# A change to a kernel

A Trainium2 kernel in Tile for eight cores. Each change is traced through the code before it is run; then its result is given, and at the end why.

## The inputs

From the reference program:

~~~python
kernel_name = 'mk_seq_postln_d1_jaxref_r8_38e36b'
~~~

The reference program's inputs, by name, type and shape, before any split over the cores:

~~~text
L0_attn_x: bfloat16 [32, 256, 128]
L0_attn_in_proj_w: bfloat16 [512, 128]
L0_attn_in_proj_b: bfloat16 [512]
L0_attn_conv_w: bfloat16 [256, 1, 4]
L0_attn_conv_b: bfloat16 [256]
L0_attn_A_log: bfloat16 [256, 16]
L0_attn_B_param: bfloat16 [256, 16]
L0_attn_C_param: bfloat16 [256, 16]
L0_attn_log_dt: bfloat16 [256]
L0_attn_out_proj_w: bfloat16 [128, 256]
L0_attn_out_proj_b: bfloat16 [128]
L0_ffn_shared_w1: bfloat16 [256, 128]
L0_ffn_shared_w2: bfloat16 [128, 256]
L0_ffn_expert_w1: bfloat16 [8, 256, 128]
L0_ffn_expert_w2: bfloat16 [8, 128, 256]
L0_ffn_router_w: bfloat16 [8, 128]
L0_ffn_ln_gamma: bfloat16 [128]
L0_ffn_ln_beta: bfloat16 [128]
~~~

## The kernel

This version passes the check below. Parts that the changes do not touch are left out, as marked.

~~~python
import concourse.bass as bass
from concourse import mybir
from concourse.libnrt import PhysicalAddress, get_dma_mask_from_physical, logical_to_physical_core_id
from concourse.masks import make_identity
BF = mybir.dt.bfloat16
F32 = mybir.dt.float32
ALU = mybir.AluOpType
ACTF = mybir.ActivationFunctionType
AX = mybir.AxisListType.X
PSUM = bass.MemoryType.PSUM
SHARD = ("core_a", "core_b", "hbm")
EPS = 1e-5
def input_shard_spec():
    return {
        "L0_attn_x": (SHARD, None, None),
        "L0_attn_A_log": (SHARD, None),
        "L0_attn_B_param": (SHARD, None),
        "L0_attn_C_param": (SHARD, None),
        "L0_attn_log_dt": (SHARD,),
        "L0_ffn_expert_w1": (SHARD, None, None),
        "L0_ffn_expert_w2": (SHARD, None, None),
    }
def kernel(tc, ins, outs):
    nc = tc.nc
    with (
        tc.sbuf_pool(name="cst", bufs=1) as cp,
        tc.sbuf_pool(name="wk", bufs=2) as wk,
        tc.tile_pool(name="psz", bufs=3, space=PSUM) as psz,
        tc.tile_pool(name="psa", bufs=2, space=PSUM) as psa,
        tc.tile_pool(name="psm", bufs=2, space=PSUM) as psm,
        tc.manual_schedule(),
        nc.allow_non_contiguous_dma(reason="small parameter vectors, toeplitz reads"),
    ):
        _body(tc, nc, ins, outs[0], cp, wk, psz, psa, psm)
def _body(tc, nc, ins, out, cp, wk, psz, psa, psm):
    A = {k.replace("L0_attn_", "").replace("L0_ffn_", ""): v for k, v in ins.items()}
    def sb(shape, dt, name):
        return cp.tile(shape, dt, name=name)
    EWall = sb([128, 8, 4, 128], BF, "EWall")
    U = [sb([128, 1024], BF, f"U{c}") for c in range(2)]
# ... lines 41 to 51 left out
    wq = sb([128, 2, 4, 128], BF, "wq")
# ... lines 53 to 57 left out
    ident = sb([128, 128], BF, "ident")
# ... lines 59 to 63 left out
    tri = sb([128, 64], BF, "tri")
# ... lines 65 to 74 left out
    C = [dict() for _ in chunks]
    H = [dict(), dict()]
    ph, phw = {}, {}
    def evac(b, eng):
        (nc.scalar.copy if eng == "act" else nc.vector.tensor_copy)(
            hc[:, 2 * b:2 * b + 2].rearrange("p t d -> p (t d)"), prv[b][:])
    def stats_act(b):
        for t in range(2):
            sq = wk.tile([128, 128], BF, name="sqa", tag="sqa")
            nc.scalar.activation(sq[:], prv[b][:, 128 * t:128 * t + 128], ACTF.Square, scale=128 ** -0.5,
                                 accum_out=mv[:, 2 * b + t:2 * b + t + 1])
    E1 = EPS * EPS / (1 + EPS)
    def stats(b):
        for t in range(2):
            sq = wk.tile([128, 128], BF, name="sq", tag="sq")
            p = hc[:, 2 * b + t, :]
            nc.vector.tensor_tensor_reduce(sq[:], p, p, 1.0 / 128, 0.0, ALU.mult, ALU.add, mv[:, 2 * b + t:2 * b + t + 1])
    def spow(b, nb):
        r = slice(2 * b, 2 * b + 2 * nb)
        nc.gpsimd.tensor_scalar(s[:, r], mv[:, r], E1, None, ALU.add)
        nc.gpsimd.tensor_tensor(s[:, r], s[:, r], mhalf[:, 0:2 * nb], ALU.pow)
    def s1pow():
        nc.gpsimd.tensor_scalar(s1[:], mv[:], EPS, None, ALU.add)
        nc.gpsimd.tensor_tensor(s1[:], s1[:], mhalf[:], ALU.pow)
    dgs = {}
    def ln1_dg(b):
        for t in (2 * b, 2 * b + 1):
            dgs[t] = wk.tile([128, 128], BF, name="dg", tag="dg", bufs=8)
            nc.vector.tensor_scalar(dgs[t][:], ident[:], s[:, t:t + 1], None, ALU.mult)
    def ln1_mm(b):
        if b == 1:
            t_ = [psm.tile([128, 128], F32, name="ph", tag="m"), psa.tile([128, 128], F32, name="ph", tag="r", bufs=2)]
            ph[b] = [x[:] for x in t_]
        else:
            t_ = psm.tile([128, 2, 128], F32, name="ph", tag="m")
            ph[b] = [t_[:, 0, :], t_[:, 1, :]]
            phw[b] = t_[:].rearrange("p t k -> p (t k)")
        for i in range(2):
            nc.tensor.matmul(ph[b][i], hc[:, 2 * b + i, :], dgs[2 * b + i][:], start=True, stop=True)
    hT = [sb([128, 512], BF, f"hT{h}") for h in range(2)]
    def ln1_hT(b, eng):
        dst = hT[b // 2][:, 256 * (b % 2):256 * (b % 2) + 256]
        for d, src in [(dst, phw[b])] if b in phw else [(dst[:, 128 * i:128 * i + 128], ph[b][i]) for i in range(2)]:
            if eng == "act":
                nc.scalar.activation(d, src, ACTF.Identity, bias=gbf[:, 1:2], scale=gbf[:, 0:1])
            else:
                nc.vector.tensor_scalar(d, src, gbf[:, 0:1], gbf[:, 1:2], ALU.mult, ALU.add)
    def logits(h):
        d = H[h]
        d["pl"] = psm.tile([128, 4, 8], F32, name="pl", tag="m")
        for t in range(4):
            nc.tensor.matmul(d["pl"][:, t, :], hT[h][:, t * 128:(t + 1) * 128], rwT[:], start=True, stop=True)
    def route_a(h):
        d = H[h]
        lm = sb([128, 4], F32, f"lm{h}")
        nc.vector.tensor_reduce(lm[:], d["pl"][:], AX, ALU.max)
        nc.vector.tensor_tensor(dl[:, 4 * h:4 * h + 4], d["pl"][:], lm[:].unsqueeze(2).broadcast_to([128, 4, 8]), ALU.subtract)
    def route_b(h):
        d = H[h]
        vv = sb([128, 4, 8], F32, f"vv{h}")
        d["v"] = sb([128, 4], BF, f"v{h}")
        nc.vector.scalar_tensor_tensor(vv[:], dl[:, 4 * h:4 * h + 4], 0.0, vidx[:], ALU.is_ge, ALU.mult)
        nc.vector.tensor_reduce(d["v"][:], vv[:], AX, ALU.max)
    def spread_mm(h):
        d = H[h]
        if h == 0:
            d["pv"] = [psa.tile([128, 256], F32, name="pv", tag="r", bufs=2), psz.tile([128, 256], F32, name="pv", tag="z")]
        else:
            d["pv"] = [psm.tile([128, 256], F32, name="pv", tag="m") for _ in range(2)]
        for t in range(4):
            nc.tensor.matmul(d["pv"][t // 2][:, (t % 2) * 128:(t % 2) * 128 + 128],
                             d["v"][:, t:t + 1].broadcast_to([128, 128]), ident[:], start=True, stop=True)
    vb = [sb([128, 512], BF, f"vb{h}") for h in range(2)]
    def spread(h, engs="da"):
        for i in range(2):
            (nc.vector.tensor_copy if engs[i] == "d" else nc.scalar.copy)(vb[h][:, 256 * i:256 * i + 256],
                                                                         H[h]["pv"][i][:])
# ... lines 152 to 159 left out
    def gate_a():
        nc.scalar.activation(th[:], dl[:], ACTF.Tanh, scale=-0.5)
        nc.gpsimd.tensor_scalar(den[:], th[:], 1.0, None, ALU.add)
        nc.gpsimd.tensor_scalar(th[:], th[:], -1.0, 1.0, ALU.mult, ALU.add)
    def gate_b():
        nc.vector.reciprocal(den[:], den[:])
        nc.gpsimd.tensor_tensor(th[:], th[:], den[:], ALU.mult)
    def gate_c():
        nc.vector.tensor_reduce(gs[:], th[:], AX, ALU.add)
        nc.gpsimd.tensor_tensor(xg[:], gs[:], s1[:], ALU.mult)
        for t in range(8):
            nc.gpsimd.tensor_scalar(x1g[:, t, :], hc[:, t, :], xg[:, t:t + 1], None, ALU.mult)
            if t == 3:
                nc.gpsimd.tensor_tensor(ge[:], gs[:], gs[:], ALU.mult)
                nc.gpsimd.tensor_scalar(ge[:], ge[:], EPS, None, ALU.mult)
    def mix(h, ts):
        for t in ts:
            nc.vector.scalar_tensor_tensor(sx[:, 4 * h + t, :], H[h]["pS"][:, t, :], gs[:, 4 * h + t:4 * h + t + 1],
                                           x1g[:, 4 * h + t, :], ALU.mult, ALU.add)
    def mix_mm(c):
        b0, nb = chunks[c]
        if c == 2:
            for t in range(2):
                nc.tensor.matmul(C[c]["pRt"][t][:], ident[:], sx[:, 2 * b0 + t, :], start=False, stop=False)
            return
        nc.tensor.matmul(C[c]["pR"][:].rearrange("p t k -> p (t k)"), ident[:],
                         sx[:, 2 * b0:2 * b0 + 2 * nb].rearrange("p t k -> p (t k)"), start=False, stop=False)
    def final_a(c):
# ... lines 188 to 199 left out
        nc.gpsimd.tensor_tensor(d["rs"][:], d["rs"][:], mhalf[:, 0:n], ALU.pow)
    def final_b(c, t, eng):
        d = C[c]
        if eng == "act":
            nc.scalar.mul(d["OUT"][:, t, :], d["pR"][:, t, :], d["rs"][:, t:t + 1])
        else:
            nc.vector.tensor_scalar(d["OUT"][:, t, :], d["pR"][:, t, :], d["rs"][:, t:t + 1], None, ALU.mult)
    def final_last():
# ... lines 208 to 219 left out
        nc.scalar.mul(d["OUT"][:, 0, :], d["pRt"][0][:], sd[:, 0:1])
        nc.vector.tensor_scalar(d["OUT"][:, 1, :], d["pRt"][1][:], sd[:, 1:2], None, ALU.mult)
    ov = out.rearrange("(r b) (p t) d -> b p r (t d)", b=4, t=2)
    def send(c, i):
# ... lines 224 to 226 left out
        for arm in tc.SwitchCoreId([mybir.EngineType.Pool, mybir.EngineType.SP]):
            rank = arm.logical % 8
            phys = [logical_to_physical_core_id(arm.logical - rank + r, arm.node_id_4) for r in range(8)]
            if rank:
                to = PhysicalAddress.from_phys(phys[0], node_id=arm.node_id_4)
                co.remote_dma(got[:, rank], src, remote_sem=co.sems[b], pid=to.pnc, routing_id=to.rid,
                              dma_engine_mask=get_dma_mask_from_physical(arm.pa.phys, phys[0]))
            else:
                if b == 0:
                    co.wait_entry_barrier(synchronizes=[OUTg[0][:]])
                inc = sum(bin(get_dma_mask_from_physical(phys[r], phys[0])).count("1") for r in range(1, 8))
                nc.sync.dma_start(out=ov[b][:, 0], in_=src)
                co.wait_inc(co.sems[b], inc, acquire=[OUTg[b][:]])
                nc.sync.dma_start(out=ov[b][:, 1:8], in_=got[:, 1:8])
    if True:
# ... lines 242 to 245 left out
        nc.gpsimd.dma_start(out=ldt[:], in_=A["log_dt"].rearrange("(h g r) -> g r h", h=2, g=4))
        def kload(eng, i, name):
            src = A[name].rearrange("(h g r) n -> g r h n", h=2, g=4)
            eng.dma_start(out=kpar[:, i, :].rearrange("g (r h n) -> g r h n", r=4, h=2), in_=src)
        kload(nc.scalar, 0, "A_log")
        nc.scalar.dma_start(out=cw[:].rearrange("p c t -> p (c t)"),
                            in_=A["conv_w"].rearrange("(p c) o t -> p (c o t)", c=2))
        nc.sync.dma_start(out=wx[:, 0].rearrange("p c k -> p (c k)"),
                            in_=ipw[0:256, :].rearrange("(p c) k -> p (c k)", c=2))
        make_identity(nc, ident[:])
        nc.gpsimd.iota(tau[:], [[1, 64]], base=0, channel_multiplier=0, allow_small_or_imprecise_dtypes=True)
        nc.gpsimd.memset(xT[:, :, 0:3], 0.0)
        cctx = tc.collective(replica_groups=[list(range(8))], sems=5,
                             shared_outs=[EWall[:], U[0][:], U[1][:], Yr[0][:], Yr[1][:]])
        with cctx as cc:
            nc.sync.dma_start(out=ib[:], in_=A["in_proj_b"][0:256].rearrange("(p c) -> p c", c=2))
# ... lines 262 to 269 left out
            nc.vector.tensor_copy(kpar[:, 3, :].rearrange("g (c n) -> g c n", n=16),
                                  ldt[:].unsqueeze(2).broadcast_to([4, 8, 16]))
            opb = sb([128, 8, 4, 32], BF, "opb")
            b2 = sb([128, 8], F32, "b2")
            nc.sync.dma_start(out=wx[:, 1], in_=ipw[256:512, :].rearrange("(c p) k -> p c k", c=2))
            for o, (n1, n2) in enumerate((("expert_w1", "expert_w2"), ("shared_w1", "shared_w2"))):
                w1 = A[n1]
                w2 = A[n2]
                if o == 0:
                    w1 = w1.rearrange("e f d -> (e f) d")
                    w2 = w2.rearrange("e f d -> (e f) d")
                nc.sync.dma_start(out=wq[:, o, 0:2, :], in_=w1.rearrange("(h p) d -> p h d", h=2))
                nc.sync.dma_start(out=wq[:, o, 2:4, :].rearrange("p h d -> p (h d)"), in_=w2[:, :])
                if o == 0:
                    nc.sync.dma_start(out=opw[:], in_=A["out_proj_w"][:, :])
# ... lines 285 to 291 left out
            def warmup(n, cols=512):
                pwm = psa.tile([128, 512], F32, name="pwm", tag="r", bufs=2)
                for _ in range(n):
                    nc.tensor.matmul(pwm[:, 0:cols], warm[:, 0:128], warm[:, 0:cols], start=True, stop=True)
            warmup(32, 96)
            kp2 = psm.tile([128, 4, 4], BF, name="kp2", tag="m")
            for i in (0, 3):
                nc.tensor.transpose(kp2[:, i, :], kpar[:, i, :], ident[0:4, 0:4])
            rate = sb([128, 4], F32, "rate")
            edt = sb([128, 4], F32, "edt")
            wgt = sb([128, 4], F32, "wgt")
            idh = ident[:].rearrange("p (r h a) -> p h r a", r=8, h=2)
            idm = sb([128, 2, 64], BF, "idm")
            nc.gpsimd.tensor_copy(idm[:].rearrange("p h (r a) -> p h r a", r=8), idh)
            kps = sb([128, 4, 4], F32, "kps")
            nc.vector.tensor_reduce(hm2[:], kmask[:].rearrange("p r h -> p h r"), AX, ALU.add)
            nc.vector.tensor_copy(kps[:, 0::3, :], kp2[:, 0::3, :])
            nc.vector.tensor_tensor(rate[:], kps[:, 0, :], kps[:, 3, :], ALU.add)
            nc.scalar.activation(rate[:], rate[:], ACTF.Exp)
            nc.scalar.activation(edt[:], kps[:, 3, :], ACTF.Exp)
            kE = sb([128, 4, 256], BF, "kE")
            kF = sb([128, 4, 64], F32, "kF")
            kx = sb([128, 4, 4], F32, "kx")
            nc.gpsimd.tensor_tensor(kF[:], rate[:].unsqueeze(2).broadcast_to([128, 4, 64]),
                                    tau[:].unsqueeze(1).broadcast_to([128, 4, 64]), ALU.mult)
            tdum = sb([1, 1], BF, "tdum")
            cwF = sb([128, 2, 4], F32, "cwF")
            diag = sb([128, 2, 4, 128], BF, "diag")
            nc.vector.tensor_copy(cwF[:], cw[:])
            def diags(ct):
                for k in range(4):
                    nc.vector.tensor_scalar(diag[:, ct, k], ident[:], cwF[:, ct, k:k + 1], None, ALU.mult)
            diags(0)
            cwf = sb([128, 2, 4], F32, "cwf")
            bu = sb([128, 2], F32, "bu")
            pc = sb([128, 2, 3], F32, "pc")
            nc.gpsimd.tensor_tensor(cwf[:], cw[:], ib[:].unsqueeze(2).broadcast_to([128, 2, 4]), ALU.mult)
            nc.gpsimd.tensor_copy(pc[:, :, 2:3], cwf[:, :, 0:1])
            nc.gpsimd.tensor_tensor(pc[:, :, 1:2], cwf[:, :, 0:1], cwf[:, :, 1:2], ALU.add)
            nc.gpsimd.tensor_tensor(pc[:, :, 0:1], pc[:, :, 1:2], cwf[:, :, 2:3], ALU.add)
            nc.gpsimd.tensor_tensor(bu[:], pc[:, :, 0], cwf[:, :, 3], ALU.add)
            nc.gpsimd.tensor_tensor(bu[:], bu[:], cb[:], ALU.add)
            nc.gpsimd.memset(tri[:], 1.0)
            for h in range(2):
                nc.gpsimd.affine_select(out=tri[64 * h:64 * h + 64], in_=tri[64 * h:64 * h + 64], pattern=[[1, 64]],
                                        base=-63, channel_multiplier=1, compare_op=ALU.is_ge, fill=0.0)
            nc.gpsimd.memset(onesm[:], 1.0 / 128)
            nc.gpsimd.memset(mhalf[:], -0.5)
            nc.gpsimd.memset(e1c[:], E1)
            WT = sb([128, 2, 4, 128], BF, "WT")
            W2T = sb([128, 8, 4, 8], BF, "W2T")
            pws = {}
            def wtap(ct):
                pws[ct] = (psm.tile([128, 2, 128], F32, name="pw", tag="m"),
                           psa.tile([128, 2, 128], F32, name="pw", tag="r", bufs=2))
                for i in range(2):
                    nc.tensor.matmul(pws[ct][i][:], wx[:, 0, ct, :], diag[:, ct, 2 * i:2 * i + 2], start=True, stop=True)
            def wcopy(ct):
                for i in range(2):
                    nc.vector.tensor_copy(WT[:, ct, 2 * i:2 * i + 2], pws[ct][i][:])
            pxs = {}
            def xtrans(bp):
                px = pxs[bp] = psz.tile([128, 2, 2, 128], BF, name="px", tag="z")
                for b in range(2):
                    for tt in range(2):
                        nc.tensor.transpose(px[:, b, tt, :], xs[:, 2 * bp + b, tt, :], ident[:])
            def xcopy(bp, eng):
                (nc.scalar.copy if eng == "act" else nc.vector.tensor_copy)(xT[:, 2 * bp:2 * bp + 2, 3:259].rearrange("k b (p t) -> k b p t", t=2),
                                      pxs[bp][:].rearrange("k b t p -> k b p t"))
            xtrans(0)
            warmup(1)
            xcopy(0, "act")
            for j, c in enumerate((64.0, 128.0, 192.0, -63.0)):
                nc.scalar.activation(kx[:, j], rate[:], ACTF.Exp, scale=c)
            nc.scalar.activation(kF[:], kF[:], ACTF.Exp)
            nc.scalar.activation(tdum[:], ones1[:], ACTF.Silu)
            nc.gpsimd.tensor_copy(kE[:, :, 0:64], kF[:])
            for j in range(3):
                nc.gpsimd.tensor_tensor(kE[:, :, 64 * j + 64:64 * j + 128], kF[:],
                                        kx[:, j].unsqueeze(2).broadcast_to([128, 4, 64]), ALU.mult)
            wtap(0)
            xtrans(1)
            wcopy(0)
            xcopy(1, "dve")
            diags(1)
            sc = sb([128, 2, 3], F32, "sc")
            hs = sb([128, 2, 3], F32, "hs")
            nhs = sb([128, 2, 3], F32, "nhs")
            EW = sb([128, 2, 4, 128], BF, "EW")
            qa = [sb([128, 4, 128], BF, f"qa{o}") for o in range(2)]
            qb = [sb([128, 4, 128], BF, f"qb{o}") for o in range(2)]
            def quant1a(o):
                nc.vector.tensor_reduce(sc[:, o, 0:2], wq[:, o, 0:2, :], AX, ALU.add, apply_absolute_value=True)
            def quant1b(o):
                nc.vector.tensor_reduce(sc[:, o, 2:3], wq[:, o, 2:4, :].rearrange("p h d -> p (h d)"), AX, ALU.add,
                                        apply_absolute_value=True)
            def quant2(o):
                nc.vector.tensor_scalar(sc[:, o, 0:2], sc[:, o, 0:2], 1.0 / 128, EPS, ALU.mult, ALU.max)
                nc.vector.tensor_scalar(sc[:, o, 2:3], sc[:, o, 2:3], 1.0 / 256, EPS, ALU.mult, ALU.max)
                nc.vector.tensor_scalar(hs[:, o], sc[:, o], 0.5, None, ALU.mult)
                nc.vector.tensor_scalar(nhs[:, o], sc[:, o], -0.5, None, ALU.mult)
            def quant3(o, j, eng=None):
                lo, hi = ((0, 1), (1, 2), (2, 4))[j]
                for q_, thr, op in ((qa, hs, ALU.is_gt), (qb, nhs, ALU.is_lt)):
                    e = nc.vector if q_ is qa else nc.gpsimd
                    if eng in (None, e):
                        e.tensor_scalar(q_[o][:, lo:hi, :], wq[:, o, lo:hi, :], thr[:, o, j:j + 1], sc[:, o, j:j + 1],
                                        op, ALU.mult)
            def quant4(o):
                nc.vector.tensor_tensor(qa[o][:], qa[o][:], qb[o][:], ALU.subtract)
            cen = sb([128, 128], BF, "cen")
            nc.gpsimd.tensor_tensor(cen[:], ident[:], onesm[:], ALU.subtract)
            def quant_t(o):
                pe = psm.tile([128, 4, 128], F32, name="pe", tag="m")
                for j in range(4):
                    nc.tensor.matmul(pe[:, j, :], qa[o][:, j, :], ident[:] if j < 2 else cen[:], start=True, stop=True)
                nc.scalar.copy(EW[:, o], pe[:])
            u = [sb([128, 4, 256], BF, f"u{c}") for c in range(2)]
            T = [sb([128, 8, 256], BF, f"T{q}") for q in range(2)]
            pTs = {}
            def kmm(q, rgs):
                for rg in rgs:
                    pool, tag = ((psa, "r"), (psm, "m"))[rg // 2]
                    pT = pTs[q, rg] = pool.tile([128, 2, 256], F32, name="pT", tag=tag, bufs=2)
                    for ii in range(2):
                        g = 2 * q + ii
                        nc.tensor.matmul(pT[:, ii, :], klhs[32 * rg:32 * rg + 32, g].rearrange("p h s -> p (h s)"),
                                         kE[32 * rg:32 * rg + 32, g, :], start=True, stop=True, tile_position=(32 * rg, 0))
            def kev(q, rg, eng):
                if eng == "act":
                    nc.scalar.copy(T[q][:, rg::4, :], pTs[q, rg][:])
                else:
                    nc.vector.tensor_copy(T[q][:, rg::4, :], pTs[q, rg][:])
            def kmaskT(q):
                nc.gpsimd.tensor_tensor(T[q][:, :, 0:64], T[q][:, :, 0:64], tri[:].unsqueeze(1).broadcast_to([128, 8, 64]),
                                        ALU.mult)
            def upart(ct, bp):
                pu = psz.tile([128, 2, 256], F32, name="pu", tag="z")
                for k in range(4):
                    nc.tensor.matmul(pu[:], WT[:, ct, k, :], xT[:, bp * 2:bp * 2 + 2, k:k + 256], start=(k == 0),
                                     stop=(k == 3))
                nc.vector.tensor_tensor(pu[:, :, 0:3], pu[:, :, 0:3], pc[:, ct, :].unsqueeze(1).broadcast_to([128, 2, 3]),
                                        ALU.subtract)
                nc.scalar.activation(u[ct][:, bp * 2:bp * 2 + 2, ::-1], pu[:], ACTF.Silu, bias=bu[:, ct:ct + 1])
            def usend(ct):
                return cc.remote_dma_broadcast_einops(
                    U[ct][:], u[ct][:].rearrange("p b t -> p (b t)"),
                    remote_sem=cc.sems[ct], rearrange="R (S a) f -> S (R a) f", sizes={"a": 16})
            klhs = sb([128, 4, 2, 64], BF, "klhs")
            upart(0, 0)
            upart(0, 1)
            kp3 = psm.tile([128, 2, 4], BF, name="kp3", tag="m")
            for i in (1, 2):
                nc.tensor.transpose(kp3[:, i - 1, :], kpar[:, i, :], ident[0:4, 0:4])
            wtap(1)
            wcopy(1)
            nc.vector.tensor_tensor(wgt[:], edt[:], kp3[:, 0, :], ALU.mult)
            nc.vector.tensor_tensor(wgt[:], wgt[:], kp3[:, 1, :], ALU.mult)
            nc.vector.tensor_tensor(wgt[:], wgt[:], kx[:, 3], ALU.mult)
            wm = sb([128, 4, 2], F32, "wm")
            nc.vector.tensor_tensor(wm[:], wgt[:].unsqueeze(2).broadcast_to([128, 4, 2]),
                                    hm2[:].unsqueeze(1).broadcast_to([128, 4, 2]), ALU.mult)
            uinc = [usend(0)]
            nc.vector.tensor_tensor(klhs[:], kF[:].unsqueeze(2).broadcast_to([128, 4, 2, 64]),
                                    wm[:].unsqueeze(3).broadcast_to([128, 4, 2, 64]), ALU.mult)
            nc.gpsimd.tensor_copy(b2[:], ibr[:])
            for b in range(2):
                nc.gpsimd.tensor_copy(opb[:, :, b].rearrange("o i (j r) -> o i j r", j=4),
                                      opw[:].rearrange("o (r i j) -> o i j r", r=8, i=8))
            nc.gpsimd.tensor_copy(opb[:, :, 2:4], opb[:, :, 0:2])
            pw2 = psm.tile([128, 2, 128], BF, name="pw2", tag="m")
            for ct in range(2):
                nc.tensor.transpose(pw2[:, ct, :], wx[:, 1, ct, :], ident[:])
            nc.scalar.copy(W2T[:].rearrange("k i j r -> k r i j"),
                           pw2[:].rearrange("k c (r i j) -> k (c r) i j", r=4, i=8))
            quant1a(0)
            upart(1, 0)
            quant1b(0)
            upart(1, 1)
            uinc.append(usend(1))
            quant2(0)
            quant3(0, 0, nc.gpsimd)
            kmm(0, range(4))
            kev(0, 0, "dve")
            kev(0, 1, "act")
            kev(0, 2, "dve")
            kev(0, 3, "act")
            kmm(1, range(4))
            kev(1, 0, "dve")
            kev(1, 1, "act")
            kmaskT(0)
            kev(1, 2, "dve")
            kev(1, 3, "act")
            nc.gpsimd.iota(vidx[:], [[0, 4], [-1, 8]], base=8, channel_multiplier=0, allow_small_or_imprecise_dtypes=True)
            gate2 = [sb([128, 2, 2, 256], BF, f"gate2{i}") for i in range(2)]
            pgs = {}
            def gates_mm(q, h, pool, tag):
                pg = pgs[q, h] = pool.tile([128, 2, 256], F32, name="pg", tag=tag)
                for ii in range(2):
                    i = 4 * h + 2 * q + ii
                    for b in range(4):
                        nc.tensor.matmul(pg[32 * b:32 * b + 32, ii, :], W2T[:, i].rearrange("k j r -> k (j r)"),
                                         xT[:, b, 3:259], start=True, stop=True, tile_position=(0, 32 * b))
            def gates_act(q, h):
                for ii in range(2):
                    i = 4 * h + 2 * q + ii
                    nc.scalar.activation(gate2[q][:, h, ii], pgs[q, h][:, ii], ACTF.Silu, bias=b2[:, i:i + 1])
            def gates(q, h, pool, tag):
                gates_mm(q, h, pool, tag)
                gates_act(q, h)
            UT = [sb([128, 4, 8, 4, 8], BF, f"UT{c}") for c in range(2)]
            def utrans(ct, kk):
                pool, tag = ((psz, "z"), (psa, "r"))[ct]
                pt = pool.tile([128, 2, 4, 64], F32, name="pt", tag=tag)
                for k2 in range(2):
                    k = 2 * kk + k2
                    for b in range(4):
                        s0 = b * 256 + (3 - k) * 64
                        for h in range(2):
                            nc.tensor.matmul(pt[64 * h:64 * h + 64, k2, b, :], U[ct][:, s0:s0 + 64], idm[:, h],
                                             start=True, stop=True, tile_position=(0, 64 * h))
                dst = UT[ct][:, 2 * kk:2 * kk + 2].rearrange("s k a b r -> s k b r a")
                src = pt[:].rearrange("s k b (r a) -> s k b r a", r=8)
                for k2 in range(2):
                    if kk == 0:
                        nc.vector.tensor_copy(dst[:, k2], src[:, k2])
                    else:
                        nc.scalar.copy(dst[:, k2], src[:, k2])
            opT = sb([128, 8, 128], BF, "opT")
            def opw_t(h):
                po = psa.tile([128, 4, 128], F32, name="po", tag="r", bufs=2)
                for i in range(4):
                    nc.tensor.matmul(po[:, i, :], opb[:, 4 * h + i].rearrange("o b c -> o (b c)"), cen[:], start=True,
                                     stop=True)
                nc.vector.tensor_copy(opT[:, 4 * h:4 * h + 4], po[:])
            Ys = [sb([128, 2, 2, 256], BF, f"Ys{i}") for i in range(2)]
            yinc = []
            pY = {}
            def conv(q):
                for h in range(2):
                    if (q, h) not in pY:
                        if (q, h) == (1, 1):
                            pY[q, h] = psa.tile([128, 2, 256], F32, name="pY", tag="s", bufs=1)
                        else:
                            pY[q, h] = psz.tile([128, 2, 256], F32, name="pY", tag="z")
                for ii in range(2):
                    for k in range(4):
                        for j in range(4):
                            for h in range(2):
                                ap = 2 * (2 * q + ii) + j // 2
                                nc.tensor.matmul(
                                    pY[q, h][32 * j:32 * j + 32, ii, 64 * k:256],
                                    UT[j % 2][64 * h:64 * h + 64, k, ap].rearrange("s b r -> s (b r)"),
                                    T[q][64 * h:64 * h + 64, 4 * ii + j, 0:256 - 64 * k],
                                    start=(k == 0), stop=(k == 3), tile_position=(64 * h, 32 * j))
            def ysend(q):
                nc.vector.tensor_copy(Ys[q][:, 0], pY[q, 0][:])
                nc.scalar.copy(Ys[q][:, 1], pY[q, 1][:])
                yinc.append(cc.remote_dma_broadcast_einops(
                    Yr[q][:].rearrange("p i t -> p (i t)"), Ys[q][:].rearrange("p h i t -> p (h i t)"),
                    remote_sem=cc.sems[2 + q], rearrange="R (j b S) f -> S (b j R) f", sizes={"j": 4, "b": 4}))
            cc.wait_inc(cc.sems[0], uinc[0], acquire=[U[0][:]])
            utrans(0, 0)
            utrans(0, 1)
            kmaskT(1)
            quant1a(1)
            quant1b(1)
            quant3(0, 1, nc.gpsimd)
            quant3(0, 2, nc.gpsimd)
            nc.gpsimd.tensor_copy(gbf[:], gb[:])
            nc.gpsimd.tensor_scalar(gbf[:, 0:1], gbf[:, 0:1], (1.0 + EPS) ** -0.5, None, ALU.mult)
            cc.wait_inc(cc.sems[1], uinc[1], acquire=[U[1][:]])
            utrans(1, 0)
            utrans(1, 1)
            gates(0, 0, psm, "m")
            po2 = psm.tile([128, 8], BF, name="po2", tag="m")
            nc.tensor.transpose(po2[:], rw[:], ident[0:8, 0:8])
            quant2(1)
            quant3(0, 0, nc.vector)
            quant3(0, 1, nc.vector)
            conv(0)
            ysend(0)
            conv(1)
            ysend(1)
            rwT = sb([128, 8], BF, "rwT")
            nc.vector.tensor_copy(rwT[:], po2[:])
            quant3(0, 2, nc.vector)
            for j in range(3):
                quant3(1, j, nc.gpsimd)
            opw_t(0)
            gates(0, 1, psm, "m")
            quant4(0)
            opw_t(1)
            gates(1, 0, psm, "m")
            prv = [psz.tile([128, 256], F32, name="pr", tag="z") for b in range(3)]
            prv.append(psa.tile([128, 256], F32, name="pr3", tag="s", bufs=1))
            def pr_init(b):
                nc.tensor.matmul(prv[b][:].rearrange("p (t k) -> p t k", t=2), bo[:].broadcast_to([128, 128]),
                                 cen[:].unsqueeze(1).broadcast_to([128, 2, 128]), start=True, stop=False)
                for tt in range(2):
                    nc.tensor.matmul(prv[b][:, tt * 128:tt * 128 + 128], xT[:, b, 3 + tt::2], cen[:], start=False,
                                     stop=False)
            pr_init(0)
            pr_init(1)
            gates(1, 1, psa, "r")
            quant_t(0)
            pr_init(2)
            pr_init(3)
            quant3(1, 0, nc.vector)
            quant3(1, 1, nc.vector)
            nc.scalar.activation(tdum[:], ones1[:], ACTF.Sqrt)
            quant_t(0)
            einc = cc.remote_dma_broadcast_einops(
                EWall[:].rearrange("p r j k -> p r (j k)"), EW[:, 0].rearrange("p j k -> p (j k)"),
                remote_sem=cc.sems[4], repeat="R p f -> S p R f")
            for q in range(2):
                cc.wait_inc(cc.sems[2 + q], yinc[q], acquire=[Yr[q][:]])
                g = wk.tile([128, 4, 256], BF, name="g", tag="g")
                nc.vector.tensor_tensor(g[:], Yr[q][:], gate2[q][:].rearrange("p h i t -> p (h i) t"), ALU.mult)
                if q == 1:
                    quant3(1, 2, nc.vector)
                    quant4(1)
                for h in range(2):
                    for ii in range(2):
                        for tt in range(2):
                            for b in range(4):
                                nc.tensor.matmul(prv[b][:, tt * 128:tt * 128 + 128], g[32 * b:32 * b + 32, 2 * h + ii, tt::2],
                                                 opT[32 * b:32 * b + 32, 4 * h + 2 * q + ii, :], start=False,
                                                 stop=(q == 1 and h == 1 and ii == 1 and tt == 1), tile_position=(32 * b, 0))
            cc.wait_inc(cc.sems[4], einc, acquire=[EWall[:]])
            def root(h):
                r = slice(4 * h, 4 * h + 4)
                nc.scalar.activation(s[:, r], mv[:, r], ACTF.Sqrt, bias=e1c[:])
                nc.vector.reciprocal(s[:, r], s[:, r])
            evac(0, "dve")
            stats_act(1)
            stats(0)
            evac(1, "act")
            evac(2, "dve")
            root(0)
            quant_t(1)
            warmup(5)
            ln1_dg(0)
# ... lines 635 to 639 left out
            stats_act(3)
            ln1_hT(0, "act")
            ln1_hT(1, "dve")
            root(1)
            nc.scalar.activation(tdum[:], ones1[:], ACTF.Silu)
            logits(0)
            route_a(0)
            ln1_dg(2)
            route_b(0)
            ln1_dg(3)
            evac(3, "act")
            s1pow()
    with tc.collective(replica_groups=[list(range(8))], sems=4, shared_outs=[o[:] for o in OUTg]) as co:
        steps = [(0, 8), (3, 8)] + [(0, e) for e in range(8)]
        steps += [(c, e) for c in (1, 2) for e in range(8)]
        SBC = 1
        hm = {}
        Ms = {}
        PM = (6, 7)
        def mask(i):
            if i <= 15 and i not in Ms:
                h, e = divmod(i, 8)
                eng, tag = (nc.gpsimd, f"Mp{i}") if i in PM else (nc.vector, "M")
                Ms[i] = wk.tile([128, 512], BF, name="M", tag=tag, bufs=1 if i in PM else 3)
                eng.tensor_scalar(Ms[i][:], vb[h][:], float(8 - e), None, ALU.is_equal)
        def masked(i):
            if i <= 15:
                h, e = divmod(i, 8)
                hm[i] = wk.tile([128, 512], BF, name="hm", tag="hm", bufs=4)
                nc.vector.tensor_tensor(hm[i][:], hT[h][:], Ms[i][:], ALU.mult)
        M2 = {}
        order2 = [(c, e) for c in (1, 2) for e in range(8)]
        def half(n):
            for m in range(n, min(n + 2, 16)):
                if m not in M2:
                    c, e = order2[m]
                    M2[m] = wk.tile([128, 256], BF, name="M2", tag="M2", bufs=3)
                    nc.vector.tensor_scalar(M2[m][:], vb[1][:, 256 * (c - 1):256 * c], float(8 - e), None, ALU.is_equal)
            c, e = order2[n]
            hm[c, e] = wk.tile([128, 256], BF, name="hm2", tag="hm2", bufs=8)
            nc.vector.tensor_tensor(hm[c, e][:], hT[1][:, 256 * (c - 1):256 * c], M2[n][:], ALU.mult)
        se_ = {}
        def w1(k, mid=None):
            c, e = steps[k]
            W = EW[:, 1] if e == 8 else EWall[:, e]
            if e == 8:
                rhs = hT[0 if c == 0 else 1][:]
            elif c == 0:
                rhs = hm[e][:]
            else:
                rhs = hm[c, e][:]
            N = rhs.shape[1]
            se = se_[k] = wk.tile([128, 2, N], BF, name="se", tag=f"se{N}", bufs=4 if N == 512 else 6)
            if N == 256:
                pz = psz.tile([128, 2, N], F32, name="pz", tag="z")
                for f in range(2):
                    nc.tensor.matmul(pz[:, f, :], W[:, f, :], rhs, start=True, stop=True)
                nc.scalar.activation(se[:], pz[:], ACTF.Silu)
            else:
                pz = [psz.tile([128, N], F32, name="pz", tag="z") for f in range(2)]
                for f in range(2):
                    nc.tensor.matmul(pz[f][:], W[:, f, :], rhs, start=True, stop=True)
                for f in range(2):
                    nc.scalar.activation(se[:, f, :], pz[f][:], ACTF.Silu)
                    if f == 0 and mid:
                        mid()
        def w2(k, ts=None):
            c, e = steps[k]
            W = EW[:, 1] if e == 8 else EWall[:, e]
            se = se_[k]
            n = se[:].shape[2] // 128
            if e == 8:
                acc = H[0 if c == 0 else 1]["pS"] = psa.tile([128, n, 128], F32, name="pS", tag="s", bufs=1)
            else:
                if e == 0:
                    if c == 2:
                        C[c]["pRt"] = [psa.tile([128, 128], F32, name="pR", tag="r", bufs=2),
                                       psa.tile([128, 128], F32, name="pRs", tag="s", bufs=1)]
                    else:
                        C[c]["pR"] = psa.tile([128, n, 128], F32, name="pR", tag="r", bufs=2)
                acc = C[c].get("pR")
            for t in range(n) if ts is None else ts:
                for f in range(2):
                    split = c == 2 and e < 8
                    nc.tensor.matmul(C[c]["pRt"][t][:] if split else acc[:, t, :], se[:, f, t * 128:(t + 1) * 128],
                                     W[:, 2 + f, :], start=(e in (0, 8) and (split or t == 0) and f == 0),
                                     stop=(e >= 7 and (split or t == n - 1) and f == 1))
        M_, X = (lambda i: (lambda: mask(i))), (lambda i: (lambda: masked(i)))
# ... lines 728 to 751 left out
        def early():
            ln1_mm(2)
            ln1_mm(3)
            ln1_hT(2, "dve")
            ln1_hT(3, "act")
            spread_mm(0)
            spread(0, "da")
# ... lines 759 to 792 left out
~~~

## The check

Each version is built for the chip and then run in the instruction-level simulator with its race detector on. The run must end, and the outputs must be finite and agree with the reference within bounds. A version can fail by a data race, a semaphore race, a deadlock, NaN or inf, wrong values, a read of memory that it has not written, or a refusal by the build. The simulator fills memory that was never written with NaN and refuses most reads of bytes that still belong to an earlier tile. Tile gives a tile its slot at its first write; tiles of one tag take their slots in the order in which the code first writes them, while other ready work may be reordered; a deadlock over slots is found when the kernel is built.

## Change 1, to the kernel above

~~~diff
--- before.py
+++ after.py
@@ -318,10 +318,11 @@
             cwF = sb([128, 2, 4], F32, "cwF")
             diag = sb([128, 2, 4, 128], BF, "diag")
             nc.vector.tensor_copy(cwF[:], cw[:])
-            def diags(ct):
-                for k in range(4):
+            def diags(ct, ks=range(4)):
+                for k in ks:
                     nc.vector.tensor_scalar(diag[:, ct, k], ident[:], cwF[:, ct, k:k + 1], None, ALU.mult)
             diags(0)
+            diags(1, (0,))
             cwf = sb([128, 2, 4], F32, "cwf")
             bu = sb([128, 2], F32, "bu")
             pc = sb([128, 2, 3], F32, "pc")
@@ -346,8 +347,8 @@
                            psa.tile([128, 2, 128], F32, name="pw", tag="r", bufs=2))
                 for i in range(2):
                     nc.tensor.matmul(pws[ct][i][:], wx[:, 0, ct, :], diag[:, ct, 2 * i:2 * i + 2], start=True, stop=True)
-            def wcopy(ct):
-                for i in range(2):
+            def wcopy(ct, halves=(0, 1)):
+                for i in halves:
                     nc.vector.tensor_copy(WT[:, ct, 2 * i:2 * i + 2], pws[ct][i][:])
             pxs = {}
             def xtrans(bp):
@@ -373,23 +374,23 @@
             xtrans(1)
             wcopy(0)
             xcopy(1, "dve")
-            diags(1)
+            diags(1, (1,))
             sc = sb([128, 2, 3], F32, "sc")
             hs = sb([128, 2, 3], F32, "hs")
             nhs = sb([128, 2, 3], F32, "nhs")
             EW = sb([128, 2, 4, 128], BF, "EW")
             qa = [sb([128, 4, 128], BF, f"qa{o}") for o in range(2)]
             qb = [sb([128, 4, 128], BF, f"qb{o}") for o in range(2)]
-            def quant1a(o):
-                nc.vector.tensor_reduce(sc[:, o, 0:2], wq[:, o, 0:2, :], AX, ALU.add, apply_absolute_value=True)
-            def quant1b(o):
-                nc.vector.tensor_reduce(sc[:, o, 2:3], wq[:, o, 2:4, :].rearrange("p h d -> p (h d)"), AX, ALU.add,
-                                        apply_absolute_value=True)
-            def quant2(o):
-                nc.vector.tensor_scalar(sc[:, o, 0:2], sc[:, o, 0:2], 1.0 / 128, EPS, ALU.mult, ALU.max)
-                nc.vector.tensor_scalar(sc[:, o, 2:3], sc[:, o, 2:3], 1.0 / 256, EPS, ALU.mult, ALU.max)
-                nc.vector.tensor_scalar(hs[:, o], sc[:, o], 0.5, None, ALU.mult)
-                nc.vector.tensor_scalar(nhs[:, o], sc[:, o], -0.5, None, ALU.mult)
+            def quant1(o, js):
+                for j in js:
+                    lo, hi = ((0, 1), (1, 2), (2, 4))[j]
+                    ab = wk.tile([128, 2, 128], BF, name="ab", tag="ab")
+                    nc.scalar.activation(ab[:, 0:hi - lo], wq[:, o, lo:hi, :], ACTF.Abs, accum_out=sc[:, o, j:j + 1])
+            def quant2(o, eng=nc.gpsimd):
+                eng.tensor_scalar(sc[:, o, 0:2], sc[:, o, 0:2], 1.0 / 128, EPS, ALU.mult, ALU.max)
+                eng.tensor_scalar(sc[:, o, 2:3], sc[:, o, 2:3], 1.0 / 256, EPS, ALU.mult, ALU.max)
+                eng.tensor_scalar(hs[:, o], sc[:, o], 0.5, None, ALU.mult)
+                eng.tensor_scalar(nhs[:, o], sc[:, o], -0.5, None, ALU.mult)
             def quant3(o, j, eng=None):
                 lo, hi = ((0, 1), (1, 2), (2, 4))[j]
                 for q_, thr, op in ((qa, hs, ALU.is_gt), (qb, nhs, ALU.is_lt)):
@@ -397,14 +398,16 @@
                     if eng in (None, e):
                         e.tensor_scalar(q_[o][:, lo:hi, :], wq[:, o, lo:hi, :], thr[:, o, j:j + 1], sc[:, o, j:j + 1],
                                         op, ALU.mult)
-            def quant4(o):
-                nc.vector.tensor_tensor(qa[o][:], qa[o][:], qb[o][:], ALU.subtract)
             cen = sb([128, 128], BF, "cen")
             nc.gpsimd.tensor_tensor(cen[:], ident[:], onesm[:], ALU.subtract)
+            neg = sb([128, 2, 128], BF, "neg")
+            nc.gpsimd.tensor_scalar(neg[:, 0], ident[:], -1.0, None, ALU.mult)
+            nc.gpsimd.tensor_scalar(neg[:, 1], cen[:], -1.0, None, ALU.mult)
             def quant_t(o):
                 pe = psm.tile([128, 4, 128], F32, name="pe", tag="m")
                 for j in range(4):
-                    nc.tensor.matmul(pe[:, j, :], qa[o][:, j, :], ident[:] if j < 2 else cen[:], start=True, stop=True)
+                    nc.tensor.matmul(pe[:, j, :], qa[o][:, j, :], ident[:] if j < 2 else cen[:], start=True, stop=False)
+                    nc.tensor.matmul(pe[:, j, :], qb[o][:, j, :], neg[:, j // 2], start=False, stop=True)
                 nc.scalar.copy(EW[:, o], pe[:])
             u = [sb([128, 4, 256], BF, f"u{c}") for c in range(2)]
             T = [sb([128, 8, 256], BF, f"T{q}") for q in range(2)]
@@ -422,12 +425,14 @@
                     nc.scalar.copy(T[q][:, rg::4, :], pTs[q, rg][:])
                 else:
                     nc.vector.tensor_copy(T[q][:, rg::4, :], pTs[q, rg][:])
-            def kmaskT(q):
-                nc.gpsimd.tensor_tensor(T[q][:, :, 0:64], T[q][:, :, 0:64], tri[:].unsqueeze(1).broadcast_to([128, 8, 64]),
+            def kmaskT(q, eng):
+                eng.tensor_tensor(T[q][:, :, 0:64], T[q][:, :, 0:64], tri[:].unsqueeze(1).broadcast_to([128, 8, 64]),
                                         ALU.mult)
-            def upart(ct, bp):
+            def upart(ct, bp, mid=None):
                 pu = psz.tile([128, 2, 256], F32, name="pu", tag="z")
                 for k in range(4):
+                    if k == 2 and mid:
+                        mid()
                     nc.tensor.matmul(pu[:], WT[:, ct, k, :], xT[:, bp * 2:bp * 2 + 2, k:k + 256], start=(k == 0),
                                      stop=(k == 3))
                 nc.vector.tensor_tensor(pu[:, :, 0:3], pu[:, :, 0:3], pc[:, ct, :].unsqueeze(1).broadcast_to([128, 2, 3]),
@@ -439,12 +444,15 @@
                     remote_sem=cc.sems[ct], rearrange="R (S a) f -> S (R a) f", sizes={"a": 16})
             klhs = sb([128, 4, 2, 64], BF, "klhs")
             upart(0, 0)
-            upart(0, 1)
+            diags(1, (2, 3))
+            def weights1():
+                wtap(1)
+                wcopy(1, (0,))
+            upart(0, 1, weights1)
+            wcopy(1, (1,))
             kp3 = psm.tile([128, 2, 4], BF, name="kp3", tag="m")
             for i in (1, 2):
                 nc.tensor.transpose(kp3[:, i - 1, :], kpar[:, i, :], ident[0:4, 0:4])
-            wtap(1)
-            wcopy(1)
             nc.vector.tensor_tensor(wgt[:], edt[:], kp3[:, 0, :], ALU.mult)
             nc.vector.tensor_tensor(wgt[:], wgt[:], kp3[:, 1, :], ALU.mult)
             nc.vector.tensor_tensor(wgt[:], wgt[:], kx[:, 3], ALU.mult)
@@ -452,8 +460,6 @@
             nc.vector.tensor_tensor(wm[:], wgt[:].unsqueeze(2).broadcast_to([128, 4, 2]),
                                     hm2[:].unsqueeze(1).broadcast_to([128, 4, 2]), ALU.mult)
             uinc = [usend(0)]
-            nc.vector.tensor_tensor(klhs[:], kF[:].unsqueeze(2).broadcast_to([128, 4, 2, 64]),
-                                    wm[:].unsqueeze(3).broadcast_to([128, 4, 2, 64]), ALU.mult)
             nc.gpsimd.tensor_copy(b2[:], ibr[:])
             for b in range(2):
                 nc.gpsimd.tensor_copy(opb[:, :, b].rearrange("o i (j r) -> o i j r", j=4),
@@ -464,24 +470,19 @@
                 nc.tensor.transpose(pw2[:, ct, :], wx[:, 1, ct, :], ident[:])
             nc.scalar.copy(W2T[:].rearrange("k i j r -> k r i j"),
                            pw2[:].rearrange("k c (r i j) -> k (c r) i j", r=4, i=8))
-            quant1a(0)
+            quant1(0, (0, 1))
             upart(1, 0)
-            quant1b(0)
+            quant1(0, (2,))
+            nc.vector.tensor_tensor(klhs[:], kF[:].unsqueeze(2).broadcast_to([128, 4, 2, 64]),
+                                    wm[:].unsqueeze(3).broadcast_to([128, 4, 2, 64]), ALU.mult)
             upart(1, 1)
             uinc.append(usend(1))
-            quant2(0)
-            quant3(0, 0, nc.gpsimd)
             kmm(0, range(4))
             kev(0, 0, "dve")
-            kev(0, 1, "act")
-            kev(0, 2, "dve")
+            kev(0, 1, "dve")
+            kev(0, 2, "act")
             kev(0, 3, "act")
-            kmm(1, range(4))
-            kev(1, 0, "dve")
-            kev(1, 1, "act")
-            kmaskT(0)
-            kev(1, 2, "dve")
-            kev(1, 3, "act")
+            kmaskT(0, nc.gpsimd)
             nc.gpsimd.iota(vidx[:], [[0, 4], [-1, 8]], base=8, channel_multiplier=0, allow_small_or_imprecise_dtypes=True)
             gate2 = [sb([128, 2, 2, 256], BF, f"gate2{i}") for i in range(2)]
             pgs = {}
@@ -501,8 +502,7 @@
                 gates_act(q, h)
             UT = [sb([128, 4, 8, 4, 8], BF, f"UT{c}") for c in range(2)]
             def utrans(ct, kk):
-                pool, tag = ((psz, "z"), (psa, "r"))[ct]
-                pt = pool.tile([128, 2, 4, 64], F32, name="pt", tag=tag)
+                pt = psz.tile([128, 2, 4, 64], F32, name="pt", tag="z")
                 for k2 in range(2):
                     k = 2 * kk + k2
                     for b in range(4):
@@ -530,7 +530,7 @@
             def conv(q):
                 for h in range(2):
                     if (q, h) not in pY:
-                        if (q, h) == (1, 1):
+                        if (q, h) == (0, 1):
                             pY[q, h] = psa.tile([128, 2, 256], F32, name="pY", tag="s", bufs=1)
                         else:
                             pY[q, h] = psz.tile([128, 2, 256], F32, name="pY", tag="z")
@@ -553,35 +553,37 @@
             cc.wait_inc(cc.sems[0], uinc[0], acquire=[U[0][:]])
             utrans(0, 0)
             utrans(0, 1)
-            kmaskT(1)
-            quant1a(1)
-            quant1b(1)
-            quant3(0, 1, nc.gpsimd)
-            quant3(0, 2, nc.gpsimd)
+            kmm(1, range(4))
+            kev(1, 0, "dve")
+            kev(1, 2, "act")
+            kev(1, 3, "act")
+            quant2(0)
+            quant3(0, 0, nc.gpsimd)
             nc.gpsimd.tensor_copy(gbf[:], gb[:])
             nc.gpsimd.tensor_scalar(gbf[:, 0:1], gbf[:, 0:1], (1.0 + EPS) ** -0.5, None, ALU.mult)
             cc.wait_inc(cc.sems[1], uinc[1], acquire=[U[1][:]])
             utrans(1, 0)
             utrans(1, 1)
+            kev(1, 1, "dve")
+            kmaskT(1, nc.vector)
+            quant1(1, range(3))
+            conv(0)
+            ysend(0)
             gates(0, 0, psm, "m")
+            conv(1)
+            ysend(1)
             po2 = psm.tile([128, 8], BF, name="po2", tag="m")
             nc.tensor.transpose(po2[:], rw[:], ident[0:8, 0:8])
+            for j in (1, 2):
+                quant3(0, j, nc.gpsimd)
             quant2(1)
-            quant3(0, 0, nc.vector)
-            quant3(0, 1, nc.vector)
-            conv(0)
-            ysend(0)
-            conv(1)
-            ysend(1)
-            rwT = sb([128, 8], BF, "rwT")
-            nc.vector.tensor_copy(rwT[:], po2[:])
-            quant3(0, 2, nc.vector)
             for j in range(3):
                 quant3(1, j, nc.gpsimd)
             opw_t(0)
             gates(0, 1, psm, "m")
-            quant4(0)
             opw_t(1)
+            rwT = sb([128, 8], BF, "rwT")
+            nc.vector.tensor_copy(rwT[:], po2[:])
             gates(1, 0, psm, "m")
             prv = [psz.tile([128, 256], F32, name="pr", tag="z") for b in range(3)]
             prv.append(psa.tile([128, 256], F32, name="pr3", tag="s", bufs=1))
@@ -591,26 +593,16 @@
                 for tt in range(2):
                     nc.tensor.matmul(prv[b][:, tt * 128:tt * 128 + 128], xT[:, b, 3 + tt::2], cen[:], start=False,
                                      stop=False)
-            pr_init(0)
-            pr_init(1)
             gates(1, 1, psa, "r")
-            quant_t(0)
-            pr_init(2)
-            pr_init(3)
-            quant3(1, 0, nc.vector)
-            quant3(1, 1, nc.vector)
+            for b in range(4):
+                pr_init(b)
             nc.scalar.activation(tdum[:], ones1[:], ACTF.Sqrt)
-            quant_t(0)
-            einc = cc.remote_dma_broadcast_einops(
-                EWall[:].rearrange("p r j k -> p r (j k)"), EW[:, 0].rearrange("p j k -> p (j k)"),
-                remote_sem=cc.sems[4], repeat="R p f -> S p R f")
             for q in range(2):
                 cc.wait_inc(cc.sems[2 + q], yinc[q], acquire=[Yr[q][:]])
                 g = wk.tile([128, 4, 256], BF, name="g", tag="g")
                 nc.vector.tensor_tensor(g[:], Yr[q][:], gate2[q][:].rearrange("p h i t -> p (h i) t"), ALU.mult)
-                if q == 1:
-                    quant3(1, 2, nc.vector)
-                    quant4(1)
+                for j in range(3):
+                    quant3(q, j, nc.vector)
                 for h in range(2):
                     for ii in range(2):
                         for tt in range(2):
@@ -618,6 +610,10 @@
                                 nc.tensor.matmul(prv[b][:, tt * 128:tt * 128 + 128], g[32 * b:32 * b + 32, 2 * h + ii, tt::2],
                                                  opT[32 * b:32 * b + 32, 4 * h + 2 * q + ii, :], start=False,
                                                  stop=(q == 1 and h == 1 and ii == 1 and tt == 1), tile_position=(32 * b, 0))
+            quant_t(0)
+            einc = cc.remote_dma_broadcast_einops(
+                EWall[:].rearrange("p r j k -> p r (j k)"), EW[:, 0].rearrange("p j k -> p (j k)"),
+                remote_sem=cc.sems[4], repeat="R p f -> S p R f")
             cc.wait_inc(cc.sems[4], einc, acquire=[EWall[:]])
             def root(h):
                 r = slice(4 * h, 4 * h + 4)
~~~

### Trace

1. Hunks in order.
 - `diags(ct, ks)`: `diag[:, 1]` is written in three pieces, (0,), (1,), (2,3).
 - `wcopy(ct, halves)`: `WT[:, ct]` by halves.
 - `quant1a/b` become `quant1` on ScalarE (`ACTF.Abs`, `accum_out=sc`), with a new `wk` tag "ab". `quant2` moves to Pool.
 - `quant4` is dropped. New `neg`; `quant_t` accumulates two matmuls per block of `pe` (tag "m").
 - `kmaskT` takes an engine. `upart` takes `mid`, and `weights1` runs inside `upart(0, 1)`.
 - `klhs` is written later. `kmm(1)` and its `kev` move after `utrans(0, *)`.
 - All `utrans` use psz "z". `pY[0,1]` takes psa "s", and `pY[1,1]` takes "z".
 - `gates(0,0)`, `po2`, `rwT`, `pr_init`, vector `quant3`, `quant_t(0)` and the `EWall` send move.

2. `diags`: does `wtap(1)` meet an unwritten `diag`? It reads `diag[:, 1, 0:2]` and `diag[:, 1, 2:4]`. Pieces k=0, k=1 and k=2,3 are all written before `upart(0, 1, weights1)`. `cwF` is copied before the first piece. All four are there.

3. `weights1` at k=2 of `upart(0,1)`: the `pu` group is open in a "z" bank. `wtap(1)` issues `start=True` into an "m" bank and an "r" bank. By the Trainium skill's PSUM page, first_mm clears bits only in the bank × quadrants it writes, so `pu` keeps its bits. `wcopy(1,(0,))` writes `WT[:, 1, 0:2]` and `wcopy(1,(1,))` writes `WT[:, 1, 2:4]`; the remaining `upart(0,1)` matmuls read `WT[:, 0, k]`. `upart(1,0)` follows both copies.

4. Slots of "m" (2), in order of first write: kp2 (0), pw0 (1), pw1 (0), kp3 (1), pw2 (0), then pT(0,2), pT(0,3), pT(1,2), pT(1,3), pg00, po2, pg01, pg10, pe(0), pe(1).
 - pw1 needs the `kps` copy and kp3 needs `wcopy(0)`, both earlier. pw2 needs `wcopy(1,(0,))`, earlier.
 - pT(1,2) and pT(1,3) need `kev(0,2)` and `kev(0,3)` on ScalarE, queued earlier.
 - pg00 and po2 need `kev(1,2)` and `kev(1,3)`, queued before `quant1(1)`.
 - pg10 needs either po2's reader or pg01's. `nc.vector.tensor_copy(rwT[:], po2[:])` stands before `gates(1, 0)`, and `gates_act(0,1)` does too. No PE instruction waits on a later one.

5. Slots of "r" (2): pwm, pwm, pw0b, pw1b, pT(0,0), pT(0,1), pT(1,0), pT(1,1), po, po, pg11. Could `kev(1, 1, "dve")`, placed after `utrans(1,1)`, hold a slot that PE needs sooner? Between `kmm(1)` and `opw_t(0)` nothing asks for "r", because `utrans(1, *)` now uses "z". `kev(1,1)` stands before `opw_t`, so the cycle does not exist.

6. Slots of "z" (3): the px and pu tiles, then utrans 00 (A), 01 (B), 10 (C), 11 (A), pY00 (B), pY10 (C), pY11 (A), prv0 (B), prv1 (C), prv2 (A).
 - utrans 11 waits for the DVE copies of utrans 00. pY00 waits for ScalarE copies of 01, and these stand before `kev(1,2)` on that queue.
 - prv0 waits for `ysend(0)`; prv1 and prv2 wait for `ysend(1)`. All come before `pr_init`.
 - "s" (1): pY01, then prv3, which waits for `nc.scalar.copy(Ys[q][:, 1], ...)` with q=0. It is queued earlier.
 Bank count is 3 + 2 + 1 + 2 = 8, as before. `pt` is 2·4·64·4 = 2048 bytes, one bank.

7. Kernel matrices. `klhs` is written from `kF` and `wm` before `kmm(0)`. T[0] receives rg 0 to 3 before `kmaskT(0, nc.gpsimd)`; conv(0) comes later. T[1] receives rg 0, 2, 3 and then 1, with `kmaskT(1, nc.vector)` after all four, so the mask never precedes its data. Its operands T[1] and tri both start at partition 0, so the two-quadrant hazard on VectorE is absent. Each `kev` reads its own bank.

8. `quant1`: the accumulation covers 128, 128 and 256 elements for j=0, 1, 2, matching the divisors 1/128, 1/128, 1/256. For j=2 the input is [128, 2, 128] with `accum_out` [128, 1]. The skill's table page says the accumulator adds fp32 results along the free dim; both free axes belong to one partition stream. `sc` is F32, so the sum is not kept in bf16. `ab` costs 2·512 bytes and `neg` 512 bytes: small growth. The two "ab" slots have only ScalarE writers, so they turn over in queue order.

9. Is every threshold ready? `quant1(0, (0, 1))` and `(2,)` precede `quant2(0)`; `quant1(1, range(3))` precedes `quant2(1)`. Pool `quant3` writes `qb[0]` at j=0 and then at 1, 2, and `qb[1]` at all j, each after its `quant2`. Vector `quant3(q, j, nc.vector)` fills `qa[0]` at q=0 and `qa[1]` at q=1. `quant_t(0)` follows the loop, and `quant_t(1)` follows `root(0)`. Pool touches only SBUF throughout.

10. `quant_t`, j=0: `qa.T @ ident` with start, then `qb.T @ neg[:, 0]` without it, giving (qa − qb).T. At j=1 the start clears the whole bank's bits, but block 0 is finished and its data stays. At j=2 and j=3, `neg[:, j // 2]` is −cen, paired with `cen`. Negation is exact in bf16, and at any element at most one of qa, qb is nonzero because sc > 0. The result equals the removed `quant4` form. `neg[:, 1]` reads `cen` after it is written on Pool.

11. Removed `quant4`: did it carry an order still needed? Printed readers of qa and qb are only `quant_t`, which now reads both directly. The old doubled `quant_t(0)` wrote identical data.

12. Cross-core order: each core sends U0, U1, Y0, Y1 before waiting for Y, then sends EW and waits on sems[4]. The EW send needs `quant_t(0)`, which follows Y waits; the Y sends of every core need only U waits. The chain U → Y → EW has no back edge. Each semaphore keeps its one send and one wait. `EW[:, 0]` is not rewritten after the send; `quant_t(1)` writes `EW[:, 1]`.

13. `pr_init` for all b precedes the g matmuls, each group in its own bank with start only at the bias. `quant_t(0)` lies after the last stop and in an "m" bank. Left-out lines (635 to 639, `final_a`, `final_last`, `send`) are not judged.

14. Weighing: no fault was found. The riskiest new access is the two-matmul `pe` accumulation together with the [128, 2, 128] accumulated Abs. The first closes by `start=False, stop=True` following its own start with no other start between; the second closes by the F32 `sc` and its matching divisors. The slot order closes by the placement of `kev(1, 1, "dve")` before `opw_t(0)`. The forecast is that the version passes.

Verdict before the run: it passes the check (chance of passing: 87 in 100).

### Result

The version passed the check.

## Why change 1 passed

A near version read memory that it had not written, or went out of bounds:

~~~text
concourse.bass_interp.WorkerFailure: Worker process crashed during simulation: 1 (exit code 1), 2 (exit code 1), 3 (exit code 1), 4 (exit code 1), 5 (exit code 1), 6 (exit code 1), 7 (exit code 1), 8 (exit code 1)
Worker 1 raised RuntimeError: Attempt to read data for sbuf tensor qa0_314 (id: 79) accessed memory that's uninitialized
(The other workers' errors are in this exception's `raised`, and on stderr.)
~~~

From that version to this one:

~~~diff
--- before.py
+++ after.py
@@ -598,5 +598,4 @@
                 pr_init(b)
             nc.scalar.activation(tdum[:], ones1[:], ACTF.Sqrt)
-            quant_t(0)
             for q in range(2):
                 cc.wait_inc(cc.sems[2 + q], yinc[q], acquire=[Yr[q][:]])
~~~

The tile at stake is the threshold product `qa[0]`. Change 1 moves its only writes into the Y loop: `quant3(q, j, nc.vector)` with q=0 fills `qa[0]` for j=0, 1, 2. The earlier writers, `quant3(0, 0, nc.vector)` and its two fellows, are removed, and so is `quant4(0)`, which rewrote the tile. `quant_t(0)` reads `qa[o][:, j, :]` as a matmul operand, so it must be issued after those three writes.

In this version the one `quant_t(0)` stands after the loop, directly before the `EWall` send. The near version differs by one line: an additional `quant_t(0)` after the `ACTF.Sqrt` activation and before `for q in range(2):`. There no instruction has written `qa[0]`, and Tile can order a read only after writes that the code has already issued. Its message names that tile: "sbuf tensor qa0_314 ... accessed memory that's uninitialized". `qb[0]` was already full there, from the Pool calls for j=0 and then j=1, 2, which fits a message that names qa0 alone. The rule comes from the message and the check: a plain matmul's read of unwritten bytes is refused.

The trace in hindsight. The forecast was right. Step 9 decided it: "`quant_t(0)` follows the loop", and all three pieces of `qa[0]` are written inside it. Step 11 saw the old doubled `quant_t(0)`, but step 14 named the `pe` accumulation and the Abs sum as riskiest, not the order of `qa[0]`'s write and read. Step 4 is right in "pw1 needs the `kps` copy and kp3 needs `wcopy(0)`": `wtap` takes one "m" tile per call, so the slots fall as listed. Step 5's "r" list, as far as it goes (to pg11), and step 6's 8 banks recount correctly. Step 13 sets aside left-out lines 635 to 639. The pass settles the accumulated Abs and the `pe` pairs in the simulator only; a chip was not run.

To carry over. When a change moves a tile's only writers later, list every reader of that tile, repeated calls included, and check that each is issued after the last piece that it reads is written.
